# A change to a kernel

A Trainium2 kernel in raw Bass. Each change is traced through the code before it is run; then its result is given, and at the end why.

## The inputs

From the reference program:

~~~python
kernel_name = 'mk_recurrent_d1_jaxref_r4_b4a310'
~~~

The reference program's inputs, by name, type and shape:

~~~text
L0_attn_x: float32 [8, 512, 512]
L0_attn_Wq: float32 [512, 512]
L0_attn_Wk: float32 [512, 512]
L0_attn_Wv: float32 [512, 512]
L0_attn_Wo: float32 [512, 512]
L0_ffn_w_fc: float32 [2048, 512]
L0_ffn_w_proj: float32 [512, 2048]
~~~

## The kernel

This version passes the check below. Parts that the changes do not touch are left out, as marked.

~~~python
from contextlib import ExitStack
import concourse.bass as bass
from concourse import mybir
F32 = mybir.dt.float32
F16 = mybir.dt.float16
BF16 = mybir.dt.bfloat16
ALU = mybir.AluOpType
ACT = mybir.ActivationFunctionType
AX_X = mybir.AxisListType.X
RMAX = bass.bass_isa.ReduceOp.max
RADD = bass.bass_isa.ReduceOp.add
P = 128
NB, S, D = 8, 512, 512
H, DK = 16, 32
NF = DK // 2
F = 4 * D
NT = S // P
ND = D // P
FC = F // P
HS = P // NF
GH = P // DK
NG = H // GH
KS = 3 * DK
KM = KS + 2
ROPE_SHRINK = 1.0 / 16
LN_EPS, BIT_EPS = 1e-5, 1e-6
MASKED = -1e30
KEY_COLS = [0, 512, 1024, 896]
PROBS = 1280
PER_ROUND = {3: 2, 2: 2, 1: 4, 0: 8}
ROUNDS = [(i, h, PER_ROUND[i]) for i in (3, 2, 1, 0) for h in range(0, H, PER_ROUND[i])]
# ... lines 32 to 37 stand in the diff
        def sb(name, shape, dt):
            return ctx.enter_context(nc.sbuf_tensor(name, shape, dt))
        def sem(name):
            return ctx.enter_context(nc.semaphore(name))
        qkT = sb("qkT", [P, 2, 2, ND, 2, 2, P], F16)
        voT = sb("voT", [P, 2, 2, ND, D], F16)
        fcT = sb("fcT", [P, ND, F], F16)
        projT = sb("projT", [P, FC, D], F16)
        stacks = sb("stacks", [P, 2, H, S], F16)
        q_stack, k_stack = stacks[:, 0], stacks[:, 1]
        arena = sb("arena", [P, 2, GH, PROBS], F32)
        probs = arena[:]
        arena_f = arena[:].rearrange("p a b c -> p (a b c)")
        hid = arena_f[:, 0:8192].bitcast(F16).rearrange("p (s f t) -> p s f t", s=2, f=FC)
        rope_prods = arena_f[:, 8192:10240].rearrange("p (k t) -> p k t", k=4)
        result = rope_prods
        xr_buf = sb("xr_buf", [P, NT, D], F32)
        x_sb = xr_buf[:]
        rope_sum = xr_buf[:].rearrange("p (a b) t -> p a b t", a=2)
        xh_buf = sb("xh_buf", [P, NT, D], F32)
        xhat = xh_buf[:]
        gelu_out = xh_buf[:, 0:2, :]
        hid_f32 = xh_buf[:, 2:4, :]
        xT = sb("xT", [P, 2, ND, S], F16)
# ... lines 62 to 68 stand in the diff
        maxT = mix[0:2 * H, 1, 0:S // 2].bitcast(F16)
        split_buf = sb("split_buf", [P, 2, 4, S], F16)
        split_f = split_buf[:].rearrange("p a b t -> p (a b t)").bitcast(F32)
        squares = split_f[:, 0:1024].rearrange("p (a t) -> p a t", a=2)
# ... lines 73 to 75 left out
        c_diag = split_f[:, 1536:2048].rearrange("p (t n) -> p t n", t=NT)
        first_c_diag = mix[:, 1, :].rearrange("p (t n) -> p t n", t=NT)
        v_sb = sb("v_sb", [P, NT, D], F32)
        ctxT = sb("ctxT", [P, 2, NG, S], F16)
        gate = sb("gate", [P, NT, D], F32)
        resid = sb("resid", [P, 2, D], F32)
        w_rowsum = sb("w_rowsum", [P, D], F16)
        ident16 = sb("ident16", [P, P], F16)
# ... lines 84 to 90 stand in the diff
        ln = sb("ln", [P, 8, NT], F32)
        norm_c = sb("norm_c", [P, NT], F32)
        minus_half = sb("minus_half", [P, NT], F32)
        ffn = sb("ffn", [P, 12, NT], F32)
        gate_scale = sb("gate_scale", [P, 2, NT], F32)
        w_part = ffn[:].rearrange("p k t -> p (k t)")[:, 0:8]
        w_all = sb("w_all", [P, 6], F32)
        scl = sb("scl", [P, 20], F32)
        raw_attn = [gate[:], ctxT[:].rearrange("p a b t -> p (a b t)").bitcast(F32).rearrange("p (a t) -> p a t", a=ND),
                    v_sb[:], rope_prods]
        raw_fc = arena_f[:, 0:8192].rearrange("p (c d) -> p c d", c=FC)
# ... lines 102 to 104 left out
        below = gate[:].rearrange("p a t -> p (a t)").bitcast(F16).rearrange("p (a t) -> p a t", a=8)
        magnitudes = ctxT[:].rearrange("p a b t -> p (a b t)").bitcast(F32)
        banks = ctx.enter_context(nc.psum_tensor("banks", [P, 8, 512], F32))
        banks16 = banks[:].rearrange("p b c -> p (b c)").bitcast(F16).rearrange("p (b c) -> p b c", b=8)
        TURN_BANKS = (6, 7, 0, 1)
        st_region = [banks[:, 0:3, :].rearrange("p b c -> p (b c)"), banks[:, 3:6, :].rearrange("p b c -> p (b c)")]
        w_dma = [sem(f"w_dma{i}") for i in range(6)]
        tab_dma, ones_dma = sem("tab_dma"), sem("ones_dma")
        stood_alone = sem("stood_alone")
        consts = sem("consts")
        w_max_ready, w_max_all = sem("w_max_ready"), sem("w_max_all")
        w_abs_part, w_abs_ready, w_abs_all = sem("w_abs_part"), sem("w_abs_ready"), sem("w_abs_all")
        attn_scl_step, ffn_scl_step = sem("attn_scl_step"), sem("ffn_scl_step")
        w_hi_ready, w_unit_ready = sem("w_hi_ready"), sem("w_unit_ready")
        w_below_pool, w_below_dve = sem("w_below_pool"), sem("w_below_dve")
        w_turned, w_kept = sem("w_turned"), sem("w_kept")
        thresholds = sem("thresholds")
        rowsum_ps, rowsum_kept = sem("rowsum_ps"), sem("rowsum_kept")
        x_dma, out_dma, max_dma = sem("x_dma"), sem("out_dma"), sem("max_dma")
        resid_dma = [sem("resid_dma0"), sem("resid_dma1")]
        stack_dma = [sem("stack_dma0"), sem("stack_dma1")]
        bn_ready, mv_ready, ln_step = sem("bn_ready"), sem("mv_ready"), sem("ln_step")
        xhat_ready, diag_ready = sem("xhat_ready"), sem("diag_ready")
        xT_ps, xhi_ready, xlo_ready = sem("xT_ps"), sem("xhi_ready"), sem("xlo_ready")
        c_ps, rope_row_ready = sem("c_ps"), sem("rope_row_ready")
        qk_ps, rope_prod_ready, rope_sum_ready = sem("qk_ps"), sem("rope_prod_ready"), sem("rope_sum_ready")
        rot_hi_ready, rot_lo_ready = sem("rot_hi_ready"), sem("rot_lo_ready")
        v_ps, v_ready = sem("v_ps"), sem("v_ready")
        wo_ps, scaled_ready, result_ready = sem("wo_ps"), sem("scaled_ready"), sem("result_ready")
        fc_ps, gelu_ready, hid_ready = sem("fc_ps"), sem("gelu_ready"), sem("hid_ready")
        hid_hi_ready, hid_lo_ready = sem("hid_hi_ready"), sem("hid_lo_ready")
        sq_ready, sq_added, sq_ps = sem("sq_ready"), sem("sq_added"), sem("sq_ps")
        down_ps, down_kept = sem("down_ps"), sem("down_kept")
        s_ps, max_ready, max_hi, max_lo = sem("s_ps"), sem("max_ready"), sem("max_hi"), sem("max_lo")
        maxT_ps, maxT_ready = sem("maxT_ps"), sem("maxT_ready")
# ... lines 140 to 146 stand in the diff
        G_FC, G_PROJ, INV_G, THR, MTHR, BIT_EPS_G, HALF_GP = 10, 11, 12, 13, 15, 17, 18
        def col(c):
            return scl[:, c:c + 1]
        units = [("attn", m, o) for m in range(3) for o in range(ND)]
        n_first = len(units)
        units += [("fc", o) for o in range(0, FC, 2)]
# ... lines 153 to 161 left out
        def alone(eng):
            eng.sem_inc(stood_alone, 1)
        @block.sync
        def _(sp):
# ... lines 166 to 169 left out
            sp.dma_start(x_sb, x[0].rearrange("(t p) d -> p t d", p=P)).then_inc(x_dma, 16)
# ... lines 171 to 185 left out
            def body(b, first=False, last=False):
# ... lines 187 to 189 left out
                else:
                    sp.wait_ge(w_kept, n_units)
                    sp.dma_start(k_stack[KS:KM, :, :], ones16[:]).then_inc(ones_dma, 16)
                for pair in range(4):
                    stack, heads = (q_stack, k_stack)[pair // 2], slice(HS * (pair % 2), HS * (pair % 2 + 1))
                    if pair == 0 and not first:
                        sp.wait_ge(st_ps, b * H)
                    sp.wait_ge(rot_lo_ready, b * 8 + 2 * pair + 2)
                    order = ((0, 0, 1), (0, 1, 0))[pair // 2]
                    for third, part in enumerate(order):
                        for half in range(2):
                            row = third * DK + half * NF
                            sp.dma_start(stack[row:row + NF, heads, :], split_buf[:, pair % 2, 2 * part + half, :]
                                         ).then_inc(stack_dma[pair % 2], 16)
                if not last:
                    sp.dma_start(x_sb, x[b + 1].rearrange("(t p) d -> p t d", p=P)).then_inc(x_dma, 16)
# ... lines 206 to 208 left out
                sp.dma_start(q_stack[KS:KM, :, :], maxT[:, :]).then_inc(max_dma, 16)
            body(0, first=True)
            with sp.Fori(1, NB - 1) as b:
                body(b)
            body(NB - 1, last=True)
            load_resid(NB - 1, 0)
            load_resid(NB - 1, 1)
            store_result(NB - 1)
            sp.wait_ge(out_dma, NB * NT * 16)
        @block.tensor
        def _(pe):
            pe.wait_ge(consts, 1)
            def turn_weights(first, end):
                for u in range(first, end):
# ... lines 223 to 225 left out
                    for k in range(8):
                        mm = pe.transpose(banks16[:, TURN_BANKS[u % 4], k * P:(k + 1) * P],
                                          ring[:, u % 4, k // 4, (k % 4) * P:(k % 4 + 1) * P], ident16[:])
                    mm.then_inc(w_turned, 1)
            def ternary_row_sums():
                pe.wait_ge(w_kept, n_units)
                for f in range(FC):
                    mm = pe.matmul(banks[:, 6, :], ones16[:], projT[:, f, :], start=(f == 0), stop=(f == FC - 1))
                mm.then_inc(rowsum_ps, 1)
            def three_products(out_ap, hi_lo, n, key):
                for c in range(n):
                    for k, (a, r) in enumerate(((0, 0), (0, 1), (1, 0))):
                        lhs, rhs = hi_lo(a, r, c)
                        mm = pe.matmul(out_ap, lhs, rhs, start=(c == 0 and k == 0), stop=(c == n - 1 and k == 2))
                return mm
            def out_projection(b):
                for t in range(NT):
                    if t == 0:
                        pe.wait_ge(ctx_lo, b * NG + NG)
                    if t >= 2:
                        pe.wait_ge(scaled_ready, b * NT + t - 1)
                    three_products(banks[:, 6 + t % 2, :],
                                   lambda a, r, c: (ctxT[:, a, c, t * P:(t + 1) * P], voT[:, 1, r, c, :]),
                                   NG, "o").then_inc(wo_ps, 1)
            def turn_tokens(b, t, first=False):
                if t == 0 and not first:
                    pe.wait_ge(probs_ready, b * H - 1)
                if t == 3 and not first:
                    pe.wait_ge(probs_ready, b * H)
                pe.wait_ge(xhat_ready, b * NT + t + 1)
                for c in range(ND):
                    mm = pe.transpose(banks[:, X_BANKS[t], c * P:(c + 1) * P], xhat[:, t, c * P:(c + 1) * P], ident32[:])
                mm.then_inc(xT_ps, 1)
            def spread_norms(b, first=False):
                if first:
                    pe.wait_ge(w_kept, n_first)
                pe.wait_ge(diag_ready, b * NT + NT)
                for t in range(NT):
                    mm = pe.matmul(banks[:, 1, t * P:(t + 1) * P], ones32[:],
                                   (first_c_diag if first else c_diag)[:, t, :], start=True, stop=True)
                mm.then_inc(c_ps, 1)
            def body(b, first=False, last=False):
                for t in range(NT):
# ... lines 269 to 273 left out
                    three_products(banks[:, t % 2, :],
                                   lambda a, r, c: (xT[:, a, c, t * P:(t + 1) * P], voT[:, 0, r, c, :]),
                                   ND, "v").then_inc(v_ps, 1)
                for pair in range(4):
                    if pair == 2 and first:
# ... lines 279 to 281 left out
                    if pair >= 2:
                        pe.wait_ge(rope_prod_ready, b * 16 + 4 * (pair - 2) + 4)
                    for half in range(2):
                        three_products(banks[:, 2 + 2 * (pair % 2) + half, :],
                                       lambda a, r, c: (qkT[:, pair // 2, r, c, pair % 2, half, :], xT[:, a, c, :]),
# ... lines 287 to 289 left out
                for f in range(FC):
                    if f < 2:
                        pe.wait_ge(v_ready, b * NT + 3 + f)
                    else:
                        pe.wait_ge(gelu_ready, b * FC + f - 1)
                    for c in range(ND):
                        for part in range(2):
                            mm = pe.matmul(banks[:, f % 2, :], fcT[:, c, f * P:(f + 1) * P], xT[:, part, c, :],
                                           start=(c == 0 and part == 0), stop=(c == ND - 1 and part == 1))
                    mm.then_inc(fc_ps, 1)
                def down():
                    for t in range(NT):
                        if t == 0:
                            if first:
                                pe.wait_ge(rowsum_kept, 1)
                            else:
# ... lines 306 to 319 stand in the diff
                                yield
                downs = down()
                given = 0
                for r, (i, h0, n) in enumerate(ROUNDS):
                    if r == 0:
                        for s in stack_dma:
                            pe.wait_ge(s, (b + 1) * 192)
                        pe.wait_ge(rope_prod_ready, b * 16 + 16)
# ... lines 328 to 331 left out
                    for k in range(n):
                        bank, at = 2 + 2 * (r % 2) + k // per_bank, (k % per_bank) * keys
                        pe.matmul(banks[:, bank, at:at + keys], q_stack[0:KS, h0 + k, i * P:(i + 1) * P],
                                  k_stack[0:KS, h0 + k, 0:keys], start=True, stop=False)
                        mm = pe.matmul(banks[:, bank, at + i * P:at + keys], ident_bf[:], mask_q[:], start=False, stop=True)
                    mm.then_inc(s_ps, 1)
                    while given < DOWN_BESIDE_SCORES * (r + 1) // NR:
                        next(downs)
                        given += 1
                pe.wait_ge(max_lo, b + 1)
                for i in range(NT):
                    mm = pe.transpose(banks16[0:2 * H, 1, i * P:(i + 1) * P],
                                      max_parts[:, i].rearrange("p s h -> p (s h)"), ident16[:])
                mm.then_inc(maxT_ps, 1)
# ... lines 346 to 357 stand in the diff
                    if h == 0:
                        pe.wait_ge(max_dma, (b + 1) * 16)
                    if h == 1:
                        pe.wait_ge(sums_read, b + 1)
                    if h >= 2:
                        pe.wait_ge(probs_ready, b * H + h - 1)
# ... lines 364 to 378 stand in the diff
                    for bank in (6, 7):
                        for k in range(GH):
                            head = GH * g + k
                            lhs = v_sb[:, j, head * DK:(head + 1) * DK] if bank == 6 else ones32[:, 0:DK]
                            mm = pe.matmul(banks[k * DK:(k + 1) * DK, bank, j * P:S], lhs, probs[:, g % 2, k, at:at + n],
                                           start=(j == 0), stop=(j == NT - 1), tile_position=(0, k * DK))
                    if j == NT - 1:
                        mm.then_inc(pv_ps, 1)
                for g in range(NG + 1):
# ... lines 388 to 393 stand in the diff
                            if k == 0:
                                for t in range(3):
                                    turn_tokens(b + 1, t)
# ... lines 397 to 406 left out
            with pe.Fori(1, NB - 1) as b:
                body(b)
            body(NB - 1, last=True)
            out_projection(NB - 1)
        @block.scalar
        def _(act):
            def keep_weights(u):
# ... lines 414 to 416 left out
                if unit[0] == "fc":
                    dst = fcT[:, :, unit[1] * P:(unit[1] + 2) * P].rearrange("p c (o n) -> p o c n", o=2)
                    mm = nc.scalar.copy(dst, src.rearrange("p (o c n) -> p o c n", o=2, c=ND))
                elif unit[0] == "proj":
                    _, o, f = unit
                    mm = nc.scalar.copy(projT[:, 4 * f:4 * f + 8, o * P:(o + 1) * P], src.rearrange("p (f n) -> p f n", f=8))
                else:
                    _, m, o = unit
                    src = src.rearrange("p (s c n) -> p s c n", s=2, c=ND)
                    if m >= 2:
                        mm = nc.scalar.copy(voT[:, m - 2, :, :, o * P:(o + 1) * P], src)
                    for part, half in [(p, h) for p in range(2) for h in range(2)] if m < 2 else []:
                        part_src = src[:, part].rearrange("p c (h f two) -> p c f h two", h=GH, two=2)[:, :, :, :, half]
                        dst = qkT[:, m, part, :, o // 2, half, :].rearrange("p c (f h) -> p c f h", h=HS)
                        mm = nc.scalar.copy(dst[:, :, :, GH * (o % 2):GH * (o % 2) + GH], part_src)
                mm.then_inc(w_kept, 1)
            def sum_magnitudes(m, k):
                raw = (raw_fc, raw_proj)[m].rearrange("p c d -> p (c d)")
                act.wait_ge(w_dma[4 + m], 16)
                if m or k:
# ... lines 437 to 447 stand in the diff
                    nc.scalar.copy(xT[:, 0, :, t * P:(t + 1) * P],
                                   banks[:, X_BANKS[t], :].rearrange("p (c n) -> p c n", c=ND)).then_inc(xhi_ready, 1)
# ... lines 450 to 456 stand in the diff
                    if first:
                        sum_magnitudes(0, t)
                    act.wait_ge(v_ps, b * NT + t + 1)
                    nc.scalar.activation(v_sb[:, t, :], banks[:, t % 2, :], ACT.Copy, scale=norm_c[:, t:t + 1]).then_inc(v_ready, 1)
                if first:
# ... lines 462 to 466 left out
                    nc.scalar.copy(w_rowsum[:], banks[:, 6, :]).then_inc(rowsum_kept, 1)
                for pair in range(4):
                    for half in range(2):
                        act.wait_ge(rope_sum_ready, b * 8 + 2 * pair + half + 1)
                        if half == 0 and pair >= 2:
                            act.wait_ge(stack_dma[pair % 2], b * 192 + 96)
                        if half == 0 and pair == 0 and not first:
                            act.wait_ge(ctx_lo, b * NG)
                        nc.scalar.copy(split_buf[:, pair % 2, half, :], rope_sum[:, pair % 2, half, :]).then_inc(rot_hi_ready, 1)
                def square(f):
                    act.wait_ge(hid_ready, b * FC + f + 1)
# ... lines 478 to 480 left out
                    if f >= 3:
                        act.wait_ge(sq_added, b * (FC - 1) + f - 2)
                    dst = sq_sum[:] if f == 0 else squares[:, f % 2, :]
                    nc.scalar.activation(dst, hid_f32[:, f % 2, :], ACT.Square).then_inc(sq_ready, 1)
                for f in range(FC):
                    act.wait_ge(fc_ps, b * FC + f + 1)
                    if f >= 2:
                        act.wait_ge(hid_ready, b * FC + f - 1)
                    nc.scalar.activation(gelu_out[:, f % 2, :], banks[:, f % 2, :], ACT.Gelu, scale=col(G_FC)).then_inc(gelu_ready, 1)
# ... lines 490 to 504 stand in the diff
                    if h % GH == 0 and g == 1 and not first:
                        act.wait_ge(out_dma, b * NT * 16)
                    if h % GH == 0 and g >= 2:
# ... lines 508 to 520 stand in the diff
            body(NB - 1, last=True)
        @block.vector
        def _(dve):
            def largest(m):
# ... lines 525 to 527 left out
            def attn_step(k, ins):
                ins.then_inc(attn_scl_step, 1)
                dve.wait_ge(attn_scl_step, k)
            def split_weights(u):
                _, m, o = units[u]
                if u >= 4:
                    dve.wait_ge(w_turned, u - 3)
                nc.vector.tensor_scalar(ring[:, u % 4, 0, :], raw_attn[m][:, o, :], col(INV + m), None, ALU.mult).then_inc(w_hi_ready, 1)
                dve.wait_ge(w_hi_ready, u + 1 if u < n_first else u + 1 - n_tern)
                nc.vector.scalar_tensor_tensor(ring[:, u % 4, 1, :], raw_attn[m][:, o, :], col(INV + m), ring[:, u % 4, 0, :],
                                               ALU.mult, ALU.subtract).then_inc(w_unit_ready, 1)
            def ffn_scales(m):
                def step(k, ins):
                    ins.then_inc(ffn_scl_step, 1)
# ... lines 542 to 546 left out
                step(1, nc.vector.tensor_scalar(gamma, gamma, 1.0 / (F * D), None, ALU.mult))
                step(2, nc.vector.tensor_scalar(col(THR + m), gamma, BIT_EPS, 0.5, ALU.add, ALU.mult))
                if m == 0:
                    step(3, nc.vector.reciprocal(col(INV_G), gamma))
                    step(4, nc.vector.scalar_tensor_tensor(col(BIT_EPS_G), col(INV_G), BIT_EPS, col(INV_G), ALU.mult, ALU.mult))
                else:
                    step(3, nc.vector.tensor_scalar(col(HALF_GP), gamma, 0.5, None, ALU.mult))
                nc.vector.tensor_scalar(col(MTHR + m), col(THR + m), -1.0, None, ALU.mult).then_inc(thresholds, 1)
# ... lines 555 to 565 left out
            def remaining_weights():
                ffn_scales(0)
                for u in range(n_first, n_first + FC // 2):
                    ternary(u)
                ffn_scales(1)
                for u in range(n_first + FC // 2, n_first + n_tern):
# ... lines 572 to 575 left out
                nc.vector.tensor_tensor(col(SVO), col(S_V), col(S_O), ALU.mult).then_inc(attn_scl_step, 1)
# ... lines 577 to 583 left out
            nc.vector.scalar_tensor_tensor(col(EXP_SCALE), col(S_Q), DK ** -0.5 / ROPE_SHRINK ** 2, col(S_K),
                                           ALU.mult, ALU.mult).then_inc(attn_scl_step, 1)
            attn_step(3, nc.vector.reciprocal(scl[:, INV:INV + 3], scl[:, S_Q:S_Q + 3]))
            def statistics(b):
                dve.wait_ge(x_dma, b * 16 + 16)
                for t in range(NT):
                    nc.vector.bn_stats(bn[:, t, :], x_sb[:, t, :]).then_inc(bn_ready, 1)
                dve.wait_ge(bn_ready, b * NT + NT)
                alone(dve)
                for t in range(NT):
                    nc.vector.bn_aggr(mean_var[:, t, :], bn[:, t, :]).then_inc(mv_ready, 1)
            def finish_context(b, g, count):
                dve.wait_ge(pv_kept, count * 2)
                nc.vector.reciprocal(inv_sums, inv_sums).then_inc(inv_ready, 1)
                dve.wait_ge(inv_ready, count)
                nc.vector.tensor_tensor(ctx_f32[:, g % 2, :], ctx_f32[:, g % 2, :], inv_sums, ALU.mult).then_inc(ctx_ready, 1)
            def scale_by_gate(b, sums):
                dve.wait_ge(rope_sum_ready, sums)
                for t in range(NT):
                    dve.wait_ge(wo_ps, b * NT + t + 1)
                    nc.vector.scalar_tensor_tensor(result[:, t, :], banks[:, 6 + t % 2, :], gate_scale[:, 1, t:t + 1],
                                                   gate[:, t, :], ALU.mult, ALU.mult).then_inc(scaled_ready, 1)
            def split_tokens(b, first=False):
                for t in range(NT):
                    dve.wait_ge(xhi_ready, b * NT + t + 1)
                    tile = xT[:, :, :, t * P:(t + 1) * P]
                    nc.vector.tensor_tensor(tile[:, 1], banks[:, X_BANKS[t], :].rearrange("p (c n) -> p c n", c=ND), tile[:, 0],
# ... lines 611 to 619 stand in the diff
                    nc.vector.tensor_tensor(rope_row[:, k, :], banks[:, 1, :], rope_tab[:, k, :], ALU.mult).then_inc(rope_row_ready, 1)
            def body(b, first=False, last=False):
                if first:
# ... lines 623 to 628 stand in the diff
                        dve.wait_ge(rope_sum_ready, b * 8 + 2 * pair)
                    dve.wait_ge(qk_ps, b * 8 + 2 * pair + 2)
                    for k, (half, table) in enumerate(((0, 0), (1, 1), (0, 1), (1, 0))):
                        nc.vector.tensor_tensor(rope_prods[:, k, :], banks[:, 2 + 2 * (pair % 2) + half, :], rope_row[:, table, :],
                                                ALU.mult).then_inc(rope_prod_ready, 1)
                    if pair >= 2:
                        dve.wait_ge(rot_lo_ready, b * 8 + 2 * (pair - 2) + 2)
                    dve.wait_ge(rope_prod_ready, b * 16 + 4 * pair + 4)
                    for half, op in enumerate((ALU.subtract, ALU.add)):
                        nc.vector.tensor_tensor(rope_sum[:, pair % 2, half, :], rope_prods[:, 2 * half, :], rope_prods[:, 2 * half + 1, :],
                                                op).then_inc(rope_sum_ready, 1)
                if not first:
                    scale_by_gate(b - 1, b * 8 + 8)
                for f in range(FC):
                    dve.wait_ge(gelu_ready, b * FC + f + 1)
                    if f >= 2:
                        dve.wait_ge(sq_ready, b * FC + f - 1)
                    nc.vector.tensor_scalar(hid_f32[:, f % 2, :], gelu_out[:, f % 2, :], col(INV_G), None, ALU.mult).then_inc(hid_ready, 1)
                    dve.wait_ge(hid_ready, b * FC + f + 1)
                    nc.vector.tensor_copy(hid[:, 0, f, :], hid_f32[:, f % 2, :]).then_inc(hid_hi_ready, 1)
                    dve.wait_ge(hid_hi_ready, b * FC + f + 1)
                    nc.vector.tensor_tensor(hid[:, 1, f, :], hid_f32[:, f % 2, :], hid[:, 0, f, :], ALU.subtract).then_inc(hid_lo_ready, 1)
                for r, (i, h0, n) in enumerate(ROUNDS):
                    if r == 0:
                        dve.wait_ge(hid_lo_ready, b * FC + FC)
                    dve.wait_ge(s_ps, b * NR + r + 1)
                    keys = (i + 1) * P
                    src = banks[:, 2 + 2 * (r % 2):4 + 2 * (r % 2), 0:512 // keys * keys]
# ... lines 657 to 665 left out
                dve.wait_ge(maxT_ps, b + 1)
                nc.vector.tensor_copy(maxT[:, :], banks16[0:2 * H, 1, 0:S]).then_inc(maxT_ready, 1)
                if not last:
                    statistics(b + 1)
# ... lines 670 to 676 stand in the diff
                dve.wait_ge(sums_read, b + 1)
                n_step = 7
                def step(k, ins):
                    ins.then_inc(ffn_step, 1)
                    dve.wait_ge(ffn_step, b * n_step + k)
                step(1, nc.vector.tensor_tensor(msq, mean, mean, ALU.mult))
                step(2, nc.vector.tensor_tensor(var, ex2, msq, ALU.subtract))
                nc.vector.tensor_scalar(var_eps, var, col(BIT_EPS_G), None, ALU.add).then_inc(var_ready, 1)
                step(3, nc.vector.tensor_scalar(neg_mean, mean, -1.0, None, ALU.mult))
                step(4, nc.vector.reciprocal(var_inv, var))
                step(5, nc.vector.tensor_tensor(nan_if_0, var, var_inv, ALU.mult))
                dve.wait_ge(rstd_ready, b + 1)
# ... lines 689 to 696 stand in the diff
                        dve.wait_ge(ctx_ready, b * NG + g)
                    if g >= 2:
                        dve.wait_ge(ctx_lo, b * NG + g - 1)
                    dve.wait_ge(pv_ps, b * NG + g + 1)
                    nc.vector.tensor_copy(ctx_f32[:, g % 2, :], banks[:, 6, :]).then_inc(pv_kept, 1)
# ... lines 702 to 717 stand in the diff
            split_tokens(0, first=True)
            body(0, first=True)
            with dve.Fori(1, NB - 1) as b:
                body(b)
            body(NB - 1, last=True)
            scale_by_gate(NB - 1, NB * 8)
        @block.gpsimd
        def _(pool):
            nc.gpsimd.memset(ones32[:], 1.0)
            nc.gpsimd.memset(ones16[:], 1.0)
            nc.gpsimd.memset(ident16[:], 0.0)
# ... lines 729 to 741 stand in the diff
                a1, r1, sq, v2, a2, r2, rr, shift = (ln[:, k, :] for k in range(8))
                def step(k, ins):
                    ins.then_inc(ln_step, 1)
                    pool.wait_ge(ln_step, b * LN_STEPS + 1 + k)
                    alone(pool)
                pool.wait_ge(mv_ready, b * NT + NT)
                if not first:
                    pool.wait_ge(v_ready, b * NT)
                    pool.wait_ge(diag_ready, b * NT)
                alone(pool)
                step(1, nc.gpsimd.tensor_scalar(a1, var, LN_EPS, None, ALU.add))
                step(2, nc.gpsimd.tensor_tensor(r1, a1, minus_half[:], ALU.pow))
                step(3, nc.gpsimd.tensor_tensor(sq, r1, r1, ALU.mult))
                step(4, nc.gpsimd.tensor_tensor(v2, sq, var, ALU.mult))
                step(5, nc.gpsimd.tensor_scalar(a2, v2, BIT_EPS, None, ALU.add))
                step(6, nc.gpsimd.tensor_tensor(r2, a2, minus_half[:], ALU.pow))
                step(7, nc.gpsimd.tensor_tensor(rr, r1, r2, ALU.mult))
# ... lines 759 to 766 stand in the diff
                    pool.wait_ge(scaled_ready, b * NT + t + 1)
                    nc.gpsimd.tensor_tensor(result[:, t, :], result[:, t, :], resid[:, t % 2, :], ALU.add).then_inc(result_ready, 1)
            def body(b, first=False, last=False):
                for pair in range(4):
                    for half in range(2):
                        pool.wait_ge(rot_hi_ready, b * 8 + 2 * pair + half + 1)
                        nc.gpsimd.tensor_tensor(split_buf[:, pair % 2, 2 + half, :], rope_sum[:, pair % 2, half, :],
                                                split_buf[:, pair % 2, half, :], ALU.subtract).then_inc(rot_lo_ready, 1)
                if not first:
                    add_x(b - 1)
                for f in range(1, FC):
                    pool.wait_ge(sq_ready, b * FC + f + 1)
                    if f >= 2:
                        pool.wait_ge(sq_added, b * (FC - 1) + f - 1)
                    nc.gpsimd.tensor_tensor(sq_sum[:], sq_sum[:], squares[:, f % 2, :], ALU.add).then_inc(sq_added, 1)
                pool.wait_ge(var_ready, b + 1)
# ... lines 783 to 797 stand in the diff
                pool.wait_ge(thresholds, m + 1)
                for k in range(m * n_tern // 2, (m + 1) * n_tern // 2):
                    if k >= 4:
                        pool.wait_ge(w_unit_ready, n_first + k - 3)
# ... lines 802 to 806 left out
            with pool.Fori(1, NB - 1) as b:
                body(b)
            body(NB - 1, last=True)
            add_x(NB - 1)
_INS = ["L0_attn_x", "L0_attn_Wq", "L0_attn_Wk", "L0_attn_Wv", "L0_attn_Wo", "L0_ffn_w_fc", "L0_ffn_w_proj"]
def rope_tables():
    import numpy as np
    inv_freq = np.exp(np.float32(-np.log(10000.0)) * np.arange(0, DK, 2, dtype=np.float32) / np.float32(DK))
    angle = np.arange(S, dtype=np.float32)[None, :] * np.repeat(inv_freq.astype(np.float32), HS)[:, None]
    return [np.ascontiguousarray(f(angle).astype(np.float32) * np.float32(ROPE_SHRINK)) for f in (np.cos, np.sin)]
def kernel(**inputs):
# ... lines 818 to 828 left out
    args.append(nc.dram_tensor("out_0_dram", (NB, S, D), F32, kind="ExternalOutput").ap())
# ... lines 830 to 832 left out
~~~

## The check

Each version is built for the chip and then run in the instruction-level simulator with its race detector on. The run must end, and the outputs must be finite and agree with the reference within bounds. A version can fail by a data race, a semaphore race, a deadlock, NaN or inf, wrong values, a read of memory that it has not written, or a refusal by the build. The simulator fills memory that was never written with NaN and refuses most reads of bytes that still belong to an earlier tile.

## Change 1, to the kernel above

~~~diff
--- before.py
+++ after.py
@@ -32,6 +32,7 @@
 NR = len(ROUNDS)
 DOWN_MATMULS = 2 * FC
 DOWN_BESIDE_SCORES = (NT - 1) * DOWN_MATMULS - 8
+DOWN_BESIDE_EXP = 12
 X_BANKS = (3, 4, 5, 2)
 def program(nc, x, w_q, w_k, w_v, w_o, w_fc, w_proj, rope_cos, rope_sin, out):
     with ExitStack() as ctx:
@@ -62,7 +63,7 @@
         rope_tab = sb("rope_tab", [P, 2, S], F32)
         mix = sb("mix", [P, 2, S], F32)
         rope_row = mix[:]
-        tanh_sb = mix[:]
+        tanh_sb = xr_buf[:]
         neg_max = mix[:, 0, 0:NT * H].rearrange("p (i h) -> p i h", i=NT)
         max_parts = mix[:, 0, 64:128].bitcast(F16).rearrange("p (i s h) -> p i s h", i=NT, s=2)
         bn = mix[:, 0, 128:128 + 6 * NT].rearrange("p (t k) -> p t k", t=NT)
@@ -84,7 +85,6 @@
         ident_bf = sb("ident_bf", [P, P], BF16)
         ident32 = sb("ident32", [P, P], F32)
         mask_q = sb("mask_q", [P, P], BF16)
-        mask_k = sb("mask_k", [P, P], BF16)
         ones32 = sb("ones32", [P, P], F32)
         ones16 = sb("ones16", [P, P], F16)
         mean_var = sb("mean_var", [P, NT, 2], F32)
@@ -140,7 +140,7 @@
         sums_read, ffn_step, var_ready, rstd_ready = sem("sums_read"), sem("ffn_step"), sem("var_ready"), sem("rstd_ready")
         ln_ready = sem("ln_ready")
         centred, tanh_ready, gate_ready = sem("centred"), sem("tanh_ready"), sem("gate_ready")
-        st_ps, probs_ready, pv_ps = sem("st_ps"), sem("probs_ready"), sem("pv_ps")
+        st_ps, probs_ready, probs_masked, pv_ps = sem("st_ps"), sem("probs_ready"), sem("probs_masked"), sem("pv_ps")
         pv_kept, inv_ready, ctx_ready = sem("pv_kept"), sem("inv_ready"), sem("ctx_ready")
         ctx_hi, ctx_lo = sem("ctx_hi"), sem("ctx_lo")
         S_Q, S_K, S_V, S_O, INV, EXP_SCALE, SVO = 0, 1, 2, 3, 4, 8, 9
@@ -306,14 +306,15 @@
                                 pe.wait_ge(scaled_ready, b * NT)
                             pe.wait_ge(gelu_ready, b * FC + FC)
                         if t >= 2:
-                            pe.wait_ge(down_kept, b * NT + t - 1)
+                            pe.wait_ge(down_kept, b * 2 + t - 1)
                         for f in range(FC):
                             for part in range(2):
                                 if t == 0 and part == 0:
                                     pe.wait_ge(hid_lo_ready, b * FC + f + 1)
                                 lhs = hid[:, part, f, t * P:(t + 1) * P]
                                 ends = dict(start=(f == 0 and part == 0), stop=(f == FC - 1 and part == 1))
-                                pe.matmul(banks[:, 0, t:t + 1], lhs, ones16[:, 0:1], **ends)
+                                if t < NT - 1:
+                                    pe.matmul(banks[:, 0, t:t + 1], lhs, ones16[:, 0:1], **ends)
                                 mm = pe.matmul(banks[:, 6 + t % 2, :], lhs, projT[:, f, :], **ends)
                                 if ends["stop"]:
                                     mm.then_inc(down_ps, 1)
@@ -346,12 +347,17 @@
                 while given < (NT - 1) * DOWN_MATMULS:
                     next(downs)
                     given += 1
+                for f in range(FC):
+                    for part in range(2):
+                        pe.matmul(banks[:, 0, NT - 1:NT], hid[:, part, f, S - P:S], ones16[:, 0:1],
+                                  start=(f == 0 and part == 0), stop=(f == FC - 1 and part == 1))
                 pe.wait_ge(sq_added, b * (FC - 1) + FC - 1)
                 for t in range(NT):
                     mm = pe.matmul(banks[:, 0, NT + t:NT + t + 1], sq_sum[:, t * P:(t + 1) * P], ones32[:, 0:1], start=True, stop=True)
                 mm.then_inc(sq_ps, 1)
-                for _ in downs:
-                    pass
+                while given < NT * DOWN_MATMULS - DOWN_BESIDE_EXP:
+                    next(downs)
+                    given += 1
                 def scores(h):
                     if h == 0 and first:
                         pe.wait_ge(ones_dma, 16)
@@ -364,15 +370,14 @@
                     ps = st_region[(h + 1) % 2]
                     for j in (0, 1, 3, 2):
                         at, n = KEY_COLS[j], S - j * P
-                        pe.matmul(ps[:, at:at + n], k_stack[0:KM, h, j * P:(j + 1) * P], q_stack[0:KM, h, j * P:S],
-                                  start=True, stop=False)
-                        mm = pe.matmul(ps[:, at:at + P], ident_bf[:], mask_k[:], start=False, stop=True)
+                        mm = pe.matmul(ps[:, at:at + n], k_stack[0:KM, h, j * P:(j + 1) * P], q_stack[0:KM, h, j * P:S],
+                                       start=True, stop=True)
                     mm.then_inc(st_ps, 1)
                 def weigh(g, j):
                     if j == 0:
-                        pe.wait_ge(probs_ready, b * H + GH * (g + 1))
+                        pe.wait_ge(probs_masked, b * H + GH * (g + 1))
                         if g == 0:
-                            pe.wait_ge(down_kept, b * NT + NT)
+                            pe.wait_ge(centred, b * NT + NT)
                         else:
                             pe.wait_ge(pv_kept, (b * NG + g) * 2)
                     at, n = KEY_COLS[j], S - j * P
@@ -388,6 +393,8 @@
                     for k in range(GH):
                         if g < NG:
                             scores(GH * g + k)
+                        for _ in range(DOWN_BESIDE_EXP // (GH - 1) if g == 0 and k < GH - 1 else 0):
+                            next(downs)
                         if g > 0 and k > 0:
                             weigh(g - 1, k - 1)
                         if g == NG and not last:
@@ -437,11 +444,10 @@
                     act.wait_ge(w_abs_part, 4 * m + k)
                 nc.scalar.activation(magnitudes, raw[:, k * 2048:(k + 1) * 2048], ACT.Abs,
                                      accum_out=w_part[:, 4 * m + k:4 * m + k + 1]).then_inc(w_abs_part, 1)
-            def normalise(b):
+            def normalise(b, t):
                 act.wait_ge(ln_ready, b + 1)
-                for t in range(NT):
-                    nc.scalar.activation(xhat[:, t, :], x_sb[:, t, :], ACT.Identity, scale=ln[:, 6, t:t + 1],
-                                         bias=ln[:, 7, t:t + 1]).then_inc(xhat_ready, 1)
+                nc.scalar.activation(xhat[:, t, :], x_sb[:, t, :], ACT.Identity, scale=ln[:, 6, t:t + 1],
+                                     bias=ln[:, 7, t:t + 1]).then_inc(xhat_ready, 1)
             def split_tokens(b):
                 for t in range(NT):
                     act.wait_ge(xT_ps, b * NT + t + 1)
@@ -450,7 +456,8 @@
             for u in range(n_first):
                 keep_weights(u)
                 if u == 7:
-                    normalise(0)
+                    for t in range(NT):
+                        normalise(0, t)
             split_tokens(0)
             def body(b, first=False, last=False):
                 for t in range(NT):
@@ -490,15 +497,9 @@
                     if f >= 1:
                         square(f - 1)
                 square(FC - 1)
-                for t in range(NT):
+                for t in range(2):
                     act.wait_ge(down_ps, b * NT + t + 1)
                     nc.scalar.copy(gate[:, t, :], banks[:, 6 + t % 2, :]).then_inc(down_kept, 1)
-                def tanh(t):
-                    act.wait_ge(centred, b * NT + t + 1)
-                    if t >= 2:
-                        act.wait_ge(gate_ready, b * NT + t - 1)
-                    nc.scalar.activation(tanh_sb[:, t % 2, :], gate[:, t, :], ACT.Tanh,
-                                         scale=gate_scale[:, 0, t:t + 1]).then_inc(tanh_ready, 1)
                 for h in range(H):
                     g = h // GH
                     act.wait_ge(st_ps, b * H + h + 1)
@@ -508,13 +509,14 @@
                         act.wait_ge(pv_ps, b * NG + g - 1)
                     nc.scalar.activation(probs[:, g % 2, h % GH, :], st_region[(h + 1) % 2][:, 0:PROBS], ACT.Exp,
                                          scale=col(EXP_SCALE)).then_inc(probs_ready, 1)
-                    if h in (5, 9):
-                        tanh((h - 5) // 2)
-                        tanh((h - 5) // 2 + 1)
-                    if h == 7 and not last:
-                        normalise(b + 1)
+                    if not last and h in (5, 7, 9, 11):
+                        normalise(b + 1, (h - 5) // 2)
                 if not last:
                     split_tokens(b + 1)
+                for t in range(NT):
+                    act.wait_ge(centred, b * NT + NT)
+                    nc.scalar.activation(tanh_sb[:, t, :], gate[:, t, :], ACT.Tanh,
+                                         scale=gate_scale[:, 0, t:t + 1]).then_inc(tanh_ready, 1)
             body(0, first=True)
             with act.Fori(1, NB - 1) as b:
                 body(b)
@@ -611,9 +613,6 @@
                                             ALU.subtract).then_inc(xlo_ready, 1)
                 if first:
                     dve.wait_ge(mv_ready, NT)
-                else:
-                    dve.wait_ge(gate_ready, b * NT)
-                if first:
                     dve.wait_ge(tab_dma, 32)
                 dve.wait_ge(c_ps, b + 1)
                 for k in range(2):
@@ -623,6 +622,8 @@
                     remaining_weights()
                 dve.wait_ge(rope_row_ready, b * 2 + 2)
                 for pair in range(4):
+                    if pair == 0 and not first:
+                        dve.wait_ge(gate_ready, b * NT)
                     if pair == 0 and first:
                         dve.wait_ge(w_unit_ready, n_units)
                     if pair >= 1:
@@ -670,7 +671,6 @@
                 mean, ex2 = ffn[:, 0, :], ffn[:, 1, :]
                 neg_mean, msq, var, var_eps = (ffn[:, k, :] for k in range(2, 6))
                 var_inv, nan_if_0, rstd, half_scale = (ffn[:, k, :] for k in range(6, 10))
-                dve.wait_ge(down_ps, b * NT + NT)
                 dve.wait_ge(sq_ps, b + 1)
                 nc.vector.tensor_scalar(ffn[:, 0:2, :].rearrange("p k t -> p (k t)"), banks[:, 0, 0:2 * NT], 1.0 / F, None,
                                         ALU.mult).then_inc(sums_read, 1)
@@ -689,8 +689,12 @@
                 step(6, nc.vector.scalar_tensor_tensor(gate_scale[:, 0, :], rstd, col(HALF_GP), nan_if_0, ALU.mult, ALU.mult))
                 step(7, nc.vector.tensor_scalar(gate_scale[:, 1, :], gate_scale[:, 0, :], col(SVO), None, ALU.mult))
                 for t in range(NT):
-                    dve.wait_ge(down_kept, b * NT + t + 1)
-                    nc.vector.scalar_tensor_tensor(gate[:, t, :], w_rowsum[:], neg_mean[:, t:t + 1], gate[:, t, :],
+                    if t < 2:
+                        dve.wait_ge(down_kept, b * 2 + t + 1)
+                    else:
+                        dve.wait_ge(down_ps, b * NT + t + 1)
+                    nc.vector.scalar_tensor_tensor(gate[:, t, :], w_rowsum[:], neg_mean[:, t:t + 1],
+                                                   gate[:, t, :] if t < 2 else banks[:, 6 + t % 2, :],
                                                    ALU.mult, ALU.add).then_inc(centred, 1)
                 def keep_context(g):
                     if g >= 1:
@@ -702,16 +706,15 @@
                     nc.vector.tensor_copy(inv_sums, banks[:, 7, :]).then_inc(pv_kept, 1)
                 def finish_gate(t):
                     dve.wait_ge(tanh_ready, b * NT + t + 1)
-                    nc.vector.scalar_tensor_tensor(gate[:, t, :], tanh_sb[:, t % 2, :], 1.0, gate[:, t, :],
+                    nc.vector.scalar_tensor_tensor(gate[:, t, :], tanh_sb[:, t, :], 1.0, gate[:, t, :],
                                                    ALU.add, ALU.mult).then_inc(gate_ready, 1)
                 for g in range(NG):
                     keep_context(g)
                     if g == 2 and not last:
                         split_tokens(b + 1)
                     finish_context(b, g, b * NG + g + 1)
-                    if g == 0 or g == 1:
-                        finish_gate(2 * g)
-                        finish_gate(2 * g + 1)
+                for t in range(NT):
+                    finish_gate(t)
             statistics(0)
             for u in range(n_first):
                 split_weights(u)
@@ -729,13 +732,11 @@
             nc.gpsimd.memset(ident_bf[:], 0.0)
             nc.gpsimd.memset(ident32[:], 0.0)
             nc.gpsimd.memset(mask_q[:], 0.0)
-            nc.gpsimd.memset(mask_k[:], 0.0)
             nc.gpsimd.memset(minus_half[:], -0.5).then_inc(ln_step, 1)
             pool.wait_ge(ln_step, 1)
             for ident in (ident16, ident_bf, ident32):
                 nc.gpsimd.affine_select(ident[:], ident[:], [[-1, P]], ALU.not_equal, 1.0, base=0, channel_multiplier=1)
-            nc.gpsimd.affine_select(mask_q[:], mask_q[:], [[-1, P]], ALU.is_ge, MASKED, base=0, channel_multiplier=1)
-            nc.gpsimd.affine_select(mask_k[:], mask_k[:], [[1, P]], ALU.is_ge, MASKED, base=0, channel_multiplier=-1).then_inc(consts, 1)
+            nc.gpsimd.affine_select(mask_q[:], mask_q[:], [[-1, P]], ALU.is_ge, MASKED, base=0, channel_multiplier=1).then_inc(consts, 1)
             LN_STEPS = 9
             def normalise(b, first=False):
                 mean, var = mean_var[:, :, 0], mean_var[:, :, 1]
@@ -759,8 +760,12 @@
                 step(8, nc.gpsimd.tensor_tensor(shift, mean, rr, ALU.mult))
                 step(9, nc.gpsimd.tensor_tensor(norm_c[:], a2, r2, ALU.mult))
                 nc.gpsimd.tensor_scalar(shift, shift, -1.0, None, ALU.mult).then_inc(ln_ready, 1)
-                for t in range(NT):
-                    nc.gpsimd.tensor_scalar((first_c_diag if first else c_diag)[:, t, :], ident32[:], norm_c[:, t:t + 1], None, ALU.mult).then_inc(diag_ready, 1)
+            def norm_diagonals(b, first=False):
+                pool.wait_ge(ln_ready, b + 1)
+                alone(pool)
+                for t in range(NT):
+                    nc.gpsimd.tensor_scalar((first_c_diag if first else c_diag)[:, t, :], ident32[:], norm_c[:, t:t + 1], None,
+                                            ALU.mult).then_inc(diag_ready, 1)
             def add_x(b):
                 for t in range(NT):
                     pool.wait_ge(resid_dma[t % 2], b * 32 + 16 * (t // 2) + 16)
@@ -783,15 +788,33 @@
                 nc.gpsimd.tensor_tensor(ffn[:, 8, :], ffn[:, 5, :], minus_half[:], ALU.pow).then_inc(rstd_ready, 1)
                 if not last:
                     normalise(b + 1)
-                for g in range(NG):
+                def mask(g):
+                    for k in range(GH):
+                        pool.wait_ge(probs_ready, b * H + GH * g + k + 1)
+                        head = probs[:, g % 2, k, :]
+                        for blocks in (head[:, 0:1024].rearrange("p (j c) -> p j c", c=512)[:, :, 0:P],
+                                       head[:, KEY_COLS[3]:KEY_COLS[3] + 2 * P].rearrange("p (j c) -> p j c", c=P)):
+                            ins = nc.gpsimd.affine_select(blocks, blocks, [[0, 2], [1, P]], ALU.is_ge, 0.0, base=0, channel_multiplier=-1)
+                        ins.then_inc(probs_masked, 1)
+                def split_context(g):
                     pool.wait_ge(ctx_ready, b * NG + g + 1)
                     alone(pool)
                     nc.gpsimd.tensor_copy(ctxT[:, 0, g, :], ctx_f32[:, g % 2, :]).then_inc(ctx_hi, 1)
                     pool.wait_ge(ctx_hi, b * NG + g + 1)
                     nc.gpsimd.tensor_tensor(ctxT[:, 1, g, :], ctx_f32[:, g % 2, :], ctxT[:, 0, g, :], ALU.subtract).then_inc(ctx_lo, 1)
+                mask(0)
+                if not last:
+                    norm_diagonals(b + 1)
+                mask(1)
+                mask(2)
+                split_context(0)
+                mask(3)
+                for g in range(1, NG):
+                    split_context(g)
             pool.wait_ge(w_max_ready, 3)
             nc.gpsimd.partition_all_reduce(scl[:, S_Q:S_Q + 3], w_all[:, 0:3], P, RMAX).then_inc(w_max_all, 1)
             normalise(0, first=True)
+            norm_diagonals(0, first=True)
             for m in range(2):
                 pool.wait_ge(w_abs_ready, m + 1)
                 nc.gpsimd.partition_all_reduce(col(G_FC + m), w_all[:, 4 + m:5 + m], P, RADD).then_inc(w_abs_all, 1)
~~~

### Trace

1. Hunks in order.
 - `DOWN_BESIDE_EXP = 12` is added.
 - `tanh_sb` moves from `mix` to `xr_buf`. `mask_k` goes, in the allocation, memset, select and matmul. Semaphore `probs_masked` is new.
 - In `down`, `down_kept` counts 2 per batch, and the bank 0 sum columns are issued only for t < 3. The column for t = 3 becomes a separate loop before `sq_ps`.
 - PE stops at 128 - 12 steps of `downs` and issues the rest beside the first scores.
 - `weigh` waits on `probs_masked`, and on `centred` for g = 0.
 - ACT: `normalise(b, t)` is spread over h = 5, 7, 9, 11, only two gate copies remain, and tanh moves to the end.
 - DVE: the `gate_ready` wait moves to pair 0, the `down_ps` wait goes, centring for t = 2, 3 reads PSUM, and `finish_gate` moves to the end.
 - Pool: `norm_diagonals`, `mask(g)` and `split_context(g)` are separated.

2. Count of `downs`. `yield` sits inside the `part` loop, after `then_inc`, so there are 4*32 = 128 yields. The rounds give 88, the next loop 96, the new loop 116. The beside loop gives 12 // 3 = 4 at each of k = 0, 1, 2, reaching 128. No `StopIteration` arises, and the last `down_ps` increment precedes the 128th yield.

3. Bank 0. Columns 0 to 2 are complete at step 96. The separate loop fills column 3, then the four squares follow, and `sq_ps` is on the last. The PSUM and TensorE pages of the Trainium skill say matmuls complete in program order, so `sums_read` sees all eight columns. Each group closes before the next `start=True` in that bank. The later t = 3 steps skip bank 0 through `if t < NT - 1`. `scores(1)`, which uses banks 0 to 2, waits for `sums_read`.

4. Banks 6 and 7. t = 2 waits `down_kept >= 2b+1`, t = 3 waits `2b+2`, and ACT gives exactly two per batch: b = 0 gives 1, 2; b = 1 gives 3, 4; b = 7 gives 15, 16. DVE reads bank 6 at `down_ps >= 4b+3` and bank 7 at `4b+4`. `weigh(0, 0)` waits `centred >= 4b+4`, so the context products start after those reads.

5. Could the late down matmuls deadlock? DVE no longer waits on the fourth `down_ps` before `sums_read`; it needs only `sq_ps`, issued before `scores(0)`. `scores(2)` needs `probs_ready >= 16b+1`, which needs exp 0, whose ACT predecessors need only `down_ps` up to 4b+2. The cycle does not form.

6. Do the late down matmuls still own their operand? `hid` is `arena_f[:, 0:8192]` as F16 with `s=2, f=FC`, 512 columns each. Thus `hid[:, 0, f]` occupies fp32 words 256f to 256f+256, and `hid[:, 1, f]` occupies 4096+256f onward. `probs` is the same arena, and head k of group 0 occupies words 1280k to 1280k+1280. The two alias, so every exp of group 0 overwrites `hid`.

7. The remaining 12 steps are steps 20 to 31 of t = 3, so f = 10 to 15 with both parts. Batch k = 0 is f = 10, 11; k = 1 is f = 12, 13; k = 2 is f = 14, 15.
 - Exp 0 writes words 0 to 1280 (part 0, f = 0 to 4); exp 1 writes 1280 to 2560 (f = 5 to 9). All of those were read before `scores(0)`, and `st_ps` follows them in order.
 - Exp 2 writes 2560 to 3840, covering part 0, f = 10 to 14. It waits `st_ps >= 16b+3`, which `scores(2)` raises. Batches k = 0 and 1 precede `scores(2)`, so f = 10 to 13 are closed.
 - Batch k = 2 is issued after `scores(2)`. Its first matmul reads `hid[:, 0, 14, 384:512]`, F16 elements 7552 to 7680, words 3776 to 3840.
 - Exp 3 starts at 3840 and waits `scores(3)`, after batch k = 2.

8. Does anything order that read before exp 2? ACT's waits at h = 2 are `act.wait_ge(st_ps, b * H + h + 1)` only; the others need `h % GH == 0`. `scores(2)` increments before the batch, and no `down_ps` wait stands on ACT after the second. The reverse order does not hold either: PE waits for at most exp 0 there, and `scores(3)` asks for exp 1. The exp writes all 1280 columns through `[:, 0:PROBS]`, so its last 64 words lie on the stationary operand of f = 14, part 0. The accesses are unordered, in every batch.

9. Masks. `mask` selects 128-column blocks at 0, 512, 896 and 1024, matching `KEY_COLS`. The pattern q - p >= 0 is the removed `mask_k`'s. Each head waits its own `probs_ready`; `weigh` waits four `probs_masked` per group. The operand is SBUF, legal for Pool. Exp sees unmasked upper scores, but the select replaces rather than multiplies.

10. Pool order. `mask(2)` before `split_context(0)` needs exps 8 to 11, which need `pv_ps >= 4b+1`, obtained from `mask(0)` and `centred`. `mask(3)` needs `pv_ps >= 4b+2`, reached with `mask(1)` and DVE's `keep_context(1)`. DVE's `keep_context(2)` needs `ctx_lo >= 4b+1`, which `split_context(0)` supplies; `keep_context(3)` needs `4b+2`, given after `mask(3)`. No cycle.

11. `tanh_sb` on `xr_buf`. The tanh writes follow `split_tokens(b+1)`, whose `xT_ps` waits follow `xhat_ready`, so ACT's reads of `x_sb` are finished. DVE's statistics precede `ln_ready`. `rope_sum` of the next batch is written after `gate_ready >= 4b` at pair 0, and the next x load follows `rot_lo_ready`.

12. Weighing: counts, PSUM banks and queue order hold. The fault met is exp 2 writing words 3776 to 3840 against the PE read of `hid[:, 0, 14]`. In time the read may often come first because exp 1 keeps ACT busy, so values could be right, but no semaphore imposes it. A detector that follows ordering reports it in the first batch. The forecast is a data race.

Verdict before the run: it fails with a data race (chance of passing: 13 in 100).

### Result

The version failed with a data race.

~~~text
RaceCondition: Single-core race (core 0)
WRITE(arena) without proper synchronization with prior op READ(arena) which is PE instruction #965, but this WRITE is only synchronized with PE instructions through #964.
Prior Instruction I-1362 :  PE Matmult out=[dt.float32@banks_set+3584:[[4096, 128], [1, 512]]] in=[dt.float16@projT_set+7168:[[8192, 128], [1, 512]], dt.float16@arena_set+7552:[[20480, 128], [1, 128]]] start_tensor_calc=False stop_tensor_calc=False tile_size=(128, 128) tile_position=(0, 0) 
Current Instruction I-4070 : ACT Activation wait:S[st_ps]>=3 out=[dt.float32@arena_set+2560:[[10240, 128], [1, 1280]]] in=[dt.float32@banks_set+1536:[[4096, 128], [1, 1280]], 0, dt.float32@scl_set+8:[[20, 128], [1, 1]], 0] func=ActivationFunctionType.Exp  update:S[probs_ready]++1
  Fi
~~~

## Trying a fix

Step 8 found it: PE #965's `arena_set+7552` F16 is word 3776, inside the write `arena_set+2560` of 1280 after `S[st_ps]>=3`. All twelve steps must precede `scores(2)`. Likewise unordered: the last `scale_by_gate` reads `gate` after the moved `finish_gate` without `gate_ready`.

~~~diff
--- before.py
+++ after.py
@@ -394,5 +394,5 @@
                         if g < NG:
                             scores(GH * g + k)
-                        for _ in range(DOWN_BESIDE_EXP // (GH - 1) if g == 0 and k < GH - 1 else 0):
+                        for _ in range(DOWN_BESIDE_EXP // 2 if g == 0 and k < 2 else 0):
                             next(downs)
                         if g > 0 and k > 0:
@@ -724,4 +724,5 @@
                 body(b)
             body(NB - 1, last=True)
+            dve.wait_ge(gate_ready, NB * NT)
             scale_by_gate(NB - 1, NB * 8)
         @block.gpsimd
~~~

Six steps follow each of `scores(0)` and `scores(1)`, so 116 + 12 still gives 128 and the third `st_ps` increment comes after every read of `hid`. Exps 0 and 1 write only words below 2560, read earlier. The new wait is for 32 `gate_ready` increments, which eight batches of four supply, so it cannot stall. The remaining risk is another hidden ordering fault, perhaps around left-out lines. Chance of passing: 80 in 100.

The patched version passed the check.

The run confirms that the two edits together remove the race; neither was tried alone, so the need for the `gate_ready` wait stays unproven, and the patched version was not run on a chip. The cure is real. It gives up the down steps after `scores(2)`. "All twelve steps must precede `scores(2)`" is too strong: exp 2 covers part 0 of f = 10 to 14, so, with the steps in this order and exp 2's wait as it is, only the nine steps through part 0 of f = 14 must. Part 0 of f = 15 lies in exp 3's words, and part 1 of f = 10 to 15 lies in group 1's half.

## Why change 1 failed

The deciding rule, from message and code: a write must be ordered after every earlier read of its bytes, and an increment on a matmul covers the matmuls issued up to it, none issued after. In the original kernel `for _ in downs: pass` finished all reads before `scores(0)`.

The Trainium skill's architecture page calls unsynchronised access a real hazard, so a chip is exposed; whether exp 2 would overtake was not run.

The trace in hindsight. Steps 7 and 8 decided it, and the message bears them out. Recounted, 88, 96, 116 and 128 steps hold. Step 10 holds a false statement that does not touch the verdict: it has `pv_ps >= 4b+2` reached with `keep_context(1)`, but `weigh(1, 0)` waits `pv_kept >= (4b+1)*2`, which `keep_context(0)` supplies, and `keep_context(1)` itself waits for `pv_ps >= 4b+2`. Step 11 follows `gate_ready` into the next batch but not to the last `scale_by_gate`, where the failing version has no such wait; the patched version adds one, and no run shows a race there. The passing run supports the closures of steps 9 to 11 as they stand in the patched version. Step 12's remark that the read may often come first is a guess about timing that no run shows.

To carry over. When reads are delayed past the semaphore increment that a writer waits for, and their operand shares a buffer with what that writer writes, list the words each delayed read covers against the words each later write covers, step by step in issue order.
